# A change to a kernel

A Trainium2 kernel in raw Bass. Each change is traced through the code before it is run; then its result is given, and at the end why.

## The inputs

From the reference program:

~~~python
kernel_name = 'mk_xattn_ffn_d2_seqx_r4_87c2b9'
~~~

The reference program's inputs, by name, type and shape:

~~~text
x: float32 [16, 128, 256]
ctx_1024: float32 [16, 128, 256]
L0_xattn_w_q: float32 [256, 256]
L0_xattn_w_k: float32 [256, 256]
L0_xattn_w_v: float32 [256, 256]
L0_ffn_w12: float32 [8, 1024, 256]
L0_ffn_w3: float32 [8, 256, 512]
L0_ffn_gate_w: float32 [8, 256]
L1_xattn_Wk: float32 [16, 16]
L1_xattn_Wq: float32 [16, 16]
L1_xattn_Wv: float32 [16, 16]
L1_ffn_clip_x: float32 [1]
L1_ffn_clip_down: float32 [1]
L1_ffn_w_gate: float32 [704, 256]
L1_ffn_w_up: float32 [704, 256]
L1_ffn_w_down: float32 [256, 704]
~~~

## The kernel

This version passes the check below. Parts that the changes do not touch are left out, as marked.

~~~python
import concourse.bass as bass
from concourse import mybir
from contextlib import ExitStack
class Tile:
    def __init__(self, t, parity, half):
        self.t, self.p, self.half = t, parity, half
def steps(eng, count, stages, peel=2):
    lead = max(a for a, _ in stages)
    end = (count - lead) // 2 * 2
    def straight(first, last):
        for t in range(first, last):
            for ahead, step in stages:
                if 0 <= t + ahead < count:
                    step(Tile(t + ahead, (t + ahead) % 2, (t + ahead) // 2))
    straight(-lead, peel)
    with eng.Fori(peel // 2, end // 2) as i:
        for p in range(2):
            for ahead, step in stages:
                n = p + ahead
                step(Tile(i * 2 + n, n % 2, i + n // 2))
    straight(end, count)
def each(eng, count, body):
    body(0)
    with eng.Fori(1, count) as i:
        body(i)
def at_least(eng, sem, value):
    if not isinstance(value, int) or value > 0:
        eng.wait_ge(sem, value)
def block_program(nc, x, ctxT, wq0T, wk0T, wv0, experts, gate_wT, wk1, wq1, wv1_blocks,
                  clip_x, clip_down, w_gate, w_up, w_down, out):
    f32, f16, bf16, i32 = mybir.dt.float32, mybir.dt.float16, mybir.dt.bfloat16, mybir.dt.int32
    ALU, ACT, AX = mybir.AluOpType, mybir.ActivationFunctionType, mybir.AxisListType
    REDUCE_MAX = bass.bass_isa.ReduceOp.max
    P = 128
    T, S, D = x.shape
    DC = D // P
    E = gate_wT.shape[1]
    HALF = experts.shape[2]
    H = 2 * HALF * P // (3 * D)
    H2 = 2 * H
    HC = H // P
    TOPK = 2
    YB = 8
    NT = TOPK * T * S // P + E - 1
    DH = wk1.shape[0]
    NH = D // DH
    I = w_gate.shape[0]
    IC = -(-I // P)
    IROWS = [min(P, I - c * P) for c in range(IC)]
    BLK = 512
    NB = T * S // BLK
    EPS = 1e-5
    NEG = -1e30
    QMAX = 127.0
    MAGIC = 1.5 * 2.0 ** 23
    WS = 64.0
    SCALE0 = float(D) ** -0.5
    SCALE1 = float(DH) ** -0.5
    st = ExitStack()
    with st:
        def sb(name, shape, dt=f32):
            return st.enter_context(nc.sbuf_tensor(name, shape, dt))
        def sem(name):
            return st.enter_context(nc.semaphore(name))
        region_w = sb("region_w", [P, E * 2 * HALF])
        region_r = sb("region_r", [P, 6144])
        region_x = sb("region_x", [P, T * D])
        class Carve:
            def __init__(self, region, at=0):
                self.region, self.at = region, at
            def __call__(self, shape, dt=f32):
# ... lines 72 to 84 left out
        xs = sb("xs", [P, T, D])
        stat = sb("stat", [P, T, 6])
# ... lines 87 to 92 left out
        ones = sb("ones", [P, P])
        causal = sb("causal", [P, P])
        below = sb("below", [P, P])
        key8 = sb("key8", [P, T, E])
        tile_no_i = sb("tile_no_i", [P, NT], i32)
        tile_no = sb("tile_no", [P, NT])
        zero_row = sb("zero_row", [P, 2 * D], f16)
        bdv = sb("bdv", [P, P])
        bdq = sb("bdq", [P, P])
        bdq2 = sb("bdq2", [P, 2, P])
        blocks = sb("blocks", [P, P])
        wq1_s = sb("wq1_s", [DH, P])
        wk1_s = sb("wk1_s", [DH, P])
        gwT = sb("gwT", [P, DC, E])
        v1h = sb("v1h", [P, T, NH, DH + 1], f16)
        v1l = sb("v1l", [P, T, NH, DH + 1], f16)
# ... lines 109 to 112 left out
        take = Carve(region_r)
        wqT, wkT, wv, m0 = [take([DC, D]) for _ in range(4)]
        xn, xT, ctT = take([2, D]), take([2, D]), take([2, DC, P])
# ... lines 116 to 120 left out
        take = Carve(region_x)
        raw = take([2, HALF])
        take = Carve(region_x)
        rows = take([T, 2 * D], f16)
        take = Carve(region_w)
        w_high, w_low = take([2 * E, HALF], f16), take([2 * E, HALF], f16)
        def w12_of(w, e, c):
            return w[:, e * 2 + c, 0:H2]
        def w3_of(w, e, c):
            return w[:, e * 2 + c // 2, H2 + c % 2 * D:H2 + (c % 2 + 1) * D]
        take = Carve(region_r)
# ... lines 132 to 134 left out
        take = Carve(region_r)
        sil = take([2, BLK])
        hid = take([2, BLK])
        xgT = take([2, 2 * D], f16)
        hTh, hTl = take([2, BLK], f16), take([2, BLK], f16)
        y_out = take([2, D])
        take = Carve(region_r)
        y_in = take([YB, TOPK, D])
        take = Carve(region_w)
        q1 = take([2, 2, DC, P])
        k1s = take([2, DC, P])
        sc1, pr1 = take([2, 4 * P]), take([2, 4 * P])
        pTh, pTl = take([2, 4 * P], f16), take([2, 4 * P], f16)
        o1 = take([NH, DH])
        nm1 = sb("nm1", [P, 2, 4])
        rc1 = sb("rc1", [P, NH])
        take = Carve(region_r, 1536)
        wraw, wqb = take([2, IC, D]), take([2, IC, D], bf16)
        wdraw = sb("wdraw", [P, DC, I])
        wdqb = sb("wdqb", [P, DC, I], bf16)
        diag = sb("diag", [P, DC, P])
        take = Carve(region_w)
# ... lines 157 to 170 left out
        sig = sb("sig", [P, 4, 2])
# ... lines 172 to 175 left out
        rows_sent = nc.dram_tensor("rows_sent", [NT * P, 2 * D], f16).ap()
        rows_back = nc.dram_tensor("rows_back", [NT * P, D], f32).ap()
        ps = st.enter_context(nc.psum_tensor("ps", [P, 8, 512], f32))
        def bank(n):
            return ps[:, n, :]
# ... lines 181 to 184 left out
        ctx_loaded = [sem("ctx_loaded0"), sem("ctx_loaded1")]
        const_ready = sem("const_ready")
        pool_step = sem("pool_step")
        bd_zero = sem("bd_zero")
        dchain = sem("dchain")
        setup_done = sem("setup_done")
        bdq2_ready = sem("bdq2_ready")
        sig_exp = sem("sig_exp")
        sig_one = sem("sig_one")
        l1q_ready = sem("l1q_ready")
        l1t_done = sem("l1t_done")
        l1t_copied = sem("l1t_copied")
        ln_ve = sem("ln_ve")
# ... lines 198 to 200 left out
        folded, folded_c = sem("folded"), sem("folded_c")
# ... lines 202 to 212 left out
        m_tr, m_trc, m_u, m_s, m_h, m_ht, m_hh, m_hl, m_y, m_yc = [
            sem(n) for n in ("m_tr", "m_trc", "m_u", "m_s", "m_h", "m_ht", "m_hh", "m_hl", "m_y", "m_yc")]
        g_in = [sem(f"g_in{n}") for n in range(YB)]
        c_kin = [sem("c_kin0"), sem("c_kin1")]
        g_one, g_two, g_fin = sem("g_one"), sem("g_two"), sem("g_fin")
        st_done = sem("st_done")
        c_xn, c_tr, c_trc, c_q, c_qc, c_k = [
            sem(n) for n in ("c_xn", "c_tr", "c_trc", "c_q", "c_qc", "c_k")]
        c_s, c_nm, c_sm, c_e, c_t, c_tc, c_tl, c_v, c_fin, c_lk = [
            sem(n) for n in ("c_s", "c_nm", "c_sm", "c_e", "c_t", "c_tc", "c_tl", "c_v", "c_fin", "c_lk")]
        d_z, d_am, d_amr, d_sc, d_lk, d_q, d_qb, d_tr, d_trc = [
            sem(n) for n in ("d_z", "d_am", "d_amr", "d_sc", "d_lk", "d_q", "d_qb", "d_tr", "d_trc")]
        g_p, g_s, g_h, g_am = [sem(n) for n in ("g_p", "g_s", "g_h", "g_am")]
        e_am, e_amr, e_sc, e_a, e_c, e_q, e_y, e_o, e_lk, e_out0, e_out1 = [
# ... lines 227 to 231 left out
        NBD = P // DH
        NW = 2 * IC + DC
        def cols(t):
            return bass.ts(t, P)
        block = st.enter_context(nc.Block())
        @block.sync
        def _(sp):
            x_v = x.rearrange("b s d -> s b d")
            sp.dma_start(xs[:, 0:T // 2, :], x_v[:, 0:T // 2, :]).then_inc(x_loaded, 16)
            sp.dma_start(xs[:, T // 2:T, :], x_v[:, T // 2:T, :]).then_inc(x_loaded, 16)
            for dst, src in ((wqT, wq0T), (wkT, wk0T), (wv, wv0)):
                sp.dma_start(dst, src.rearrange("(c p) h -> p c h", p=P)).then_inc(w_loaded, 16)
            def load_tile(k):
                at_least(sp, a_s, k.t - 1)
                sp.dma_start(ctT[:, k.p, :, :],
                             ctxT[k.t, :, :].rearrange("(c p) s -> p c s", p=P)).then_inc(ctx_loaded[k.p], 16)
                at_least(sp, w_lo, k.t - 1)
                sp.dma_start(raw[:, k.p, :], experts[k.t, :, :]).then_inc(w_in[k.p], 16)
            steps(sp, T, [(2, load_tile)])
            sp.wait_ge(b_rc, T)
            full = I // P
            for n, src in enumerate((w_gate, w_up)):
                sp.dma_start(wraw[:, n, 0:full, :],
                             src[0:full * P, :].rearrange("(c p) d -> p c d", p=P)).then_inc(l1w_loaded, 16)
                sp.dma_start(wraw[0:I - full * P, n, full, :], src[full * P:I, :]).then_inc(l1w_loaded, 16)
            sp.dma_start(wdraw[:, :, :], w_down.rearrange("(c p) i -> p c i", p=P)).then_inc(l1w_loaded, 16)
            def rows_in(k):
                at_least(sp, m_tr, k.t - 1)
                sp.dma_start(xg_in[:, k.p, :], rows_sent[bass.ts(k.t, P), :]).then_inc(m_in[k.p], 16)
            def rows_out(k):
                sp.wait_ge(m_yc, k.t + 1)
                sp.dma_start(rows_back[bass.ts(k.t, P), :], y_out[:, k.p, :]).then_inc(m_back[k.p], 16)
            sp.wait_ge(sent, TOPK * T * 16)
            steps(sp, NT, [(3, rows_in), (0, rows_out)])
            def load_keys(k):
                if isinstance(k.t, int) and k.t == 0:
                    sp.wait_ge(m_y, NT)
                if not isinstance(k.t, int) or k.t >= 2:
                    sp.wait_ge(c_s, (k.t - 1) * 4)
                sp.dma_start(k1s[:, k.p, :, :],
                             ctxT[k.t, :, :].rearrange("(c p) s -> p c s", p=P)).then_inc(c_kin[k.p], 16)
            steps(sp, T, [(2, load_keys)])
            def store(k):
                sp.wait_ge(e_o, k.t + 1)
                sp.dma_start(out[k.t, :, :], oo[:, k.p, :]).then_inc(e_out[k.p], 16)
            steps(sp, T, [(0, store)])
            for p in range(2):
                sp.wait_ge(e_out[p], 16 * (T // 2))
        @block.gpsimd
        def _(pool):
            nc.gpsimd.memset(ident[:, :], 0.0).then_inc(pool_step, 1)
            nc.gpsimd.memset(causal[:, :], 0.0).then_inc(pool_step, 1)
            nc.gpsimd.memset(v1h[:, :, :, DH:DH + 1], 1.0)
            nc.gpsimd.memset(v1l[:, :, :, DH:DH + 1], 0.0)
            nc.gpsimd.memset(zero_row[:, :], 0.0).then_inc(zero_ready, 1)
            nc.gpsimd.memset(ones[:, :], 1.0).then_inc(pool_step, 1)
            for j in range(E):
                nc.gpsimd.memset(key8[:, :, j:j + 1], float(E - j))
# ... lines 290 to 305 left out
            nc.gpsimd.tensor_copy(ident_h[:, :], ident[:, :])
            nc.gpsimd.tensor_copy(ident_b[:, :], ident[:, :]).then_inc(const_ready, 1)
            pool.wait_ge(r_slot, 1)
            pool.wait_ge(zeroed, 16)
            for t in range(T):
                for j in range(TOPK):
# ... lines 312 to 315 left out
            for p in range(2):
                pool.wait_ge(m_back[p], 16 * ((NT + 1 - p) // 2))
            for t in range(T):
                if t >= YB:
                    pool.wait_ge(g_two, t - YB + 1)
                for j in range(TOPK):
                    pool.indirect_dma_start(
                        out=y_in[:, t % YB, j, :], in_=rows_back[:, :], out_offset=None,
                        in_offset=bass.IndirectOffsetOnAxis(ap=slot_i[:, t, j:j + 1], axis=0)
                    ).then_inc(g_in[t % YB], 16)
            pool.wait_ge(d_am, 1)
            nc.gpsimd.partition_all_reduce(am[:, 1:2], am[:, 0:1], P, REDUCE_MAX).then_inc(d_amr, 1)
            pool.wait_ge(e_am, 1)
            nc.gpsimd.partition_all_reduce(am[:, 5:6], am[:, 4:5], P, REDUCE_MAX).then_inc(e_amr, 1)
        @block.tensor
        def _(pe):
            mm = nc.tensor.matmul
            pe.wait_ge(const_ready, 1)
            pe.wait_ge(w_loaded, 48)
            pe.wait_ge(bd_loaded, 16 * 6)
            for m in range(DC):
                for c in range(DC):
                    mm(bank(0)[:, m * D:(m + 1) * D], wqT[:, c, m * P:(m + 1) * P], wkT[:, c, :],
                       start=(c == 0), stop=(c == DC - 1))
            mm(bank(1)[:, 0:P], wq1_s[:, :], wk1_s[:, :], start=True, stop=True).then_inc(folded, 1)
            pe.wait_ge(folded_c, 1)
            def transposes(k):
                pe.wait_ge(a_xn, k.t + 1)
                for c in range(DC):
                    last = nc.tensor.transpose(bank(0)[:, c * P:(c + 1) * P],
                                               xn[:, k.p, c * P:(c + 1) * P], ident[:, :])
                last.then_inc(a_tr, 1)
# ... lines 348 to 363 left out
            def scores(k):
                pe.wait_ge(a_qkc, k.t + 1)
                for c in range(DC):
                    last = mm(bank(6 + k.p)[:, D:D + P], gT[:, k.p, c * P:(c + 1) * P],
                              ctT[:, k.p, c, :], start=(c == 0), stop=(c == DC - 1))
                last.then_inc(a_s, 1)
            def prob_transpose(k):
                pe.wait_ge(a_e, k.t + 1)
                nc.tensor.transpose(bank(6 + k.p)[:, D + P:D + 2 * P], pr[:, k.p, :],
                                    ident[:, :]).then_inc(a_pt, 1)
            def attend(k):
                pe.wait_ge(a_ptc, k.t + 1)
                pe.wait_ge(a_vl, k.t + 1)
                mm(bank(4 + k.p)[:, 0:D], prT[:, k.p, :], v0[:, k.p, :], start=True,
                   stop=True).then_inc(a_o, 1)
            steps(pe, T, [(0, scores), (1, projections), (0, prob_transpose), (2, transposes), (0, attend)])
            pe.wait_ge(a_fin, T)
            def b_transposes(k):
                pe.wait_ge(b_xn, k.t + 1)
                for c in range(DC):
                    last = nc.tensor.transpose(bank(k.p)[:, c * P:(c + 1) * P],
                                               xn[:, k.p, c * P:(c + 1) * P], ident[:, :])
                last.then_inc(b_tr, 1)
            def router(k):
                pe.wait_ge(b_f, k.t + 1)
                at_least(pe, b_rc, k.t - 1)
                for c in range(DC):
                    last = mm(bank(2 + k.p)[:, 0:E], xT[:, k.p, c * P:(c + 1) * P], gwT[:, c, :],
                              start=(c == 0), stop=(c == DC - 1))
                last.then_inc(b_r, 1)
# ... lines 394 to 427 left out
            def m_transposes(k):
                pe.wait_ge(m_in[k.p], (k.half + 1) * 16)
                bk = bank(0).bitcast(f16)
                for c in range(2 * DC):
                    last = nc.tensor.transpose(bk[:, c * P:(c + 1) * P],
                                               xg_in[:, k.p, c * P:(c + 1) * P], ident_h[:, :])
                last.then_inc(m_tr, 1)
            def up(k):
                e = pe.value_load(tile_e[0:1, bass.ts(k.t, 1)], min_val=0, max_val=E - 1)
                pe.wait_ge(m_trc, k.t + 1)
                terms = [(a, w, c) for c in range(DC) for a, w in ((0, w_high), (0, w_low), (DC, w_high))]
                for n in range(2):
                    for m, (a, w, c) in enumerate(terms):
                        last = mm(bank(1 + 2 * k.p + n), xgT[:, k.p, (a + c) * P:(a + c + 1) * P],
                                  w12_of(w, e, c)[:, n * H:(n + 1) * H],
                                  start=(m == 0), stop=(m == len(terms) - 1))
                last.then_inc(m_u, 1)
            def h_transposes(k):
                pe.wait_ge(m_h, k.t + 1)
                for c in range(HC):
                    last = nc.tensor.transpose(bank(5)[:, c * P:(c + 1) * P],
                                               hid[:, k.p, c * P:(c + 1) * P], ident[:, :])
                last.then_inc(m_ht, 1)
            def down(k):
                e = pe.value_load(tile_e[0:1, bass.ts(k.t, 1)], min_val=0, max_val=E - 1)
                pe.wait_ge(m_hl, k.t + 1)
                terms = [(a, w, c) for c in range(HC) for a, w in ((hTh, w_high), (hTh, w_low), (hTl, w_high))]
                for m, (a, w, c) in enumerate(terms):
                    last = mm(bank(6 + k.p)[:, 0:D], a[:, k.p, c * P:(c + 1) * P], w3_of(w, e, c),
                              start=(m == 0), stop=(m == len(terms) - 1))
                last.then_inc(m_y, 1)
            pe.wait_ge(r_slot, 1)
            steps(pe, NT, [(1, up), (2, m_transposes), (0, down), (1, h_transposes)])
            def c_transposes(k):
                pe.wait_ge(c_xn, k.t + 1)
                for c in range(DC):
                    last = nc.tensor.transpose(bank(1)[:, c * P:(c + 1) * P],
                                               xn[:, 0, c * P:(c + 1) * P], ident[:, :])
                last.then_inc(c_tr, 1)
            def c_project(k):
                pe.wait_ge(c_trc, k.t + 1)
                for par in range(2):
                    last = mm(bank(1)[:, par * D:(par + 1) * D], bdq2[:, par, :], xT[:, 0, 0:D],
                              start=True, stop=True)
                last.then_inc(c_q, 1)
            def c_scores(s):
                def step(k):
                    if s == 0:
                        pe.wait_ge(c_qc, k.t + 1)
                        pe.wait_ge(c_kin[k.p], (k.half + 1) * 16)
                    for c in range(DC):
                        for par in range(2):
                            last = mm(bank(4 + s)[:, (2 * c + par) * P:(2 * c + par + 1) * P],
                                      q1[32 * s:32 * s + 32, k.p, par, c, :],
                                      k1s[32 * s:32 * s + 32, k.p, c, :], start=True, stop=True)
                    last.then_inc(c_s, 1)
                return step
            def c_ptrans(s):
                def step(k):
                    pe.wait_ge(c_e, k.t * 4 + (s + 1))
                    for j in range(4):
                        last = nc.tensor.transpose(bank(2 + s % 2)[:, j * P:(j + 1) * P],
                                                   pr1[:, s % 2, j * P:(j + 1) * P], ident[:, :])
                    last.then_inc(c_t, 1)
                return step
            def c_values(s):
                def step(k):
                    pe.wait_ge(c_tl, k.t * 4 + (s + 1))
                    if s == 0:
                        at_least(pe, c_fin, k.t)
                    for c in range(DC):
                        for par in range(2):
                            h = c * NBD + 2 * s + par
                            at = (2 * c + par) * P
                            terms = ((pTh, v1h), (pTh, v1l), (pTl, v1h))
                            for m, (a, v) in enumerate(terms):
                                last = mm(bank(0)[:, h * (DH + 1):(h + 1) * (DH + 1)],
                                          a[:, s % 2, at:at + P], v[:, k.t, h, :],
                                          start=(m == 0), stop=(m == len(terms) - 1))
                    last.then_inc(c_v, 1)
                return step
            pe.wait_ge(st_done, 1)
            stages = []
            for s in range(4):
# ... lines 512 to 519 left out
            def d_transposes(k):
                pe.wait_ge(d_qb, k.t + 1)
                at_least(pe, d_trc, k.t - 1)
                bk = bank(k.p).bitcast(bf16)
                for c in range(DC):
                    last = nc.tensor.transpose(bk[:, c * P:(c + 1) * P], zqb[:, k.p, c * P:(c + 1) * P],
                                               ident_b[:, :])
                last.then_inc(d_tr, 1)
# ... lines 528 to 530 left out
            def gate_up(b):
                for c in range(IC):
                    r = IROWS[c]
                    if c < IC - 1:
                        back = c - 1 if c == IC - 2 else c - 2
                        at_least(pe, g_h, b * IC + back if back > 0 else b * IC)
                    for w in range(2):
                        for dk in range(DC):
                            last = mm(ps[0:r, 2 * (c % 3) + w, :], wguT[:, w, dk, c * P:c * P + r],
                                      zqT[:, dk, bass.ts(b, BLK)], start=(dk == 0), stop=(dk == DC - 1))
                    last.then_inc(g_p, 1)
            each(pe, NB, gate_up)
            pe.wait_ge(g_am, NB * IC)
            def last_down(b):
                pe.wait_ge(e_q, (b + 1) * IC)
                for j in range(BLK // P):
                    at_least(pe, e_f, b * 4 + (j - 1))
                    for c in range(IC):
                        r = IROWS[c]
                        last = mm(bank(6 + j % 2)[:, 0:D], hq[0:r, c, j * P:(j + 1) * P], wdT[0:r, c, :],
                                  start=(c == 0), stop=(c == IC - 1))
                    last.then_inc(e_y, 1)
            each(pe, NB, last_down)
        @block.scalar
        def _(act):
# ... lines 556 to 568 left out
            def roots(n):
                act.wait_ge(ln_ve, n + 1)
                act.activation(root, var_eps, ACT.Sqrt).then_inc(ln_root, 1)
            roots(0)
            def transposed(k):
                act.wait_ge(a_tr, k.t + 1)
                at_least(act, a_qk, k.t - 1)
                act.copy(xT[:, k.p, :], bank(0)[:, 0:D]).then_inc(a_trc, 1)
            def qk_copy(k):
                act.wait_ge(a_qk, k.t + 1)
                act.copy(gT[:, k.p, :], bank(2 + k.p)[:, 0:D]).then_inc(a_qkc, 1)
            def v_copy(k):
                act.wait_ge(a_v, k.t + 1)
                act.copy(v0[:, k.p, :], bank(4 + k.p)[:, 0:D])
                act.copy(v1h[:, k.t, :, 0:DH],
                         bank(4 + k.p)[:, D:2 * D].rearrange("p (h e) -> p h e", e=DH)).then_inc(a_vc, 1)
            def exps(k):
                act.wait_ge(a_sm, k.t + 1)
                act.activation(pr[:, k.p, :], sc[:, k.p, :], ACT.Exp, bias=nmax[:, k.p:k.p + 1],
                               accum_out=psum_row[:, k.p:k.p + 1]).then_inc(a_e, 1)
            def pt_copy(k):
                act.wait_ge(a_pt, k.t + 1)
                act.copy(prT[:, k.p, :], bank(6 + k.p)[:, D + P:D + 2 * P]).then_inc(a_ptc, 1)
            act.wait_ge(const_ready, 1)
            nc.scalar.preload_act_table(ACT.Exp)
            def weights_high(k):
                act.wait_ge(w_in[k.p], (k.half + 1) * 16)
                act.mul(w_high[:, k.t, :], raw[:, k.p, :], WS).then_inc(w_hi, 1)
# ... lines 597 to 600 left out
            def b_high(k):
                act.wait_ge(b_xn, k.t + 1)
                act.copy(rows[:, k.t, 0:D], xn[:, k.p, :]).then_inc(b_hi, 1)
                act.wait_ge(b_tr, k.t + 1)
                at_least(act, b_r, k.t - 1)
                act.copy(xT[:, k.p, 0:D], bank(k.p)[:, 0:D]).then_inc(b_f, 1)
# ... lines 607 to 626 left out
            act.wait_ge(l1t_done, n + 1)
            act.copy(wdrow[:, :], bank(0)[:, 0:D]).then_inc(l1t_copied, 1)
            nc.scalar.preload_act_table(ACT.Silu)
            def m_tcopy(k):
                act.wait_ge(m_tr, k.t + 1)
                act.copy(xgT[:, k.p, :], bank(0).bitcast(f16)[:, 0:2 * D]).then_inc(m_trc, 1)
            def silu(k):
                act.wait_ge(m_u, k.t + 1)
                act.activation(sil[:, k.p, :], bank(1 + 2 * k.p), ACT.Silu, scale=1.0 / WS).then_inc(m_s, 1)
            def high(k):
                act.wait_ge(m_ht, k.t + 1)
                act.copy(hTh[:, k.p, :], bank(5)).then_inc(m_hh, 1)
            steps(act, NT, [(1, silu), (2, m_tcopy), (1, high)])
            roots(2)
            nc.scalar.preload_act_table(ACT.Exp)
            def c_xcopy(k):
                act.wait_ge(c_tr, k.t + 1)
                act.copy(xT[:, 0, 0:D], bank(1)[:, 0:D]).then_inc(c_trc, 1)
            def c_qcopy(k):
                act.wait_ge(c_q, k.t + 1)
                act.copy(q1[:, k.p, :, :, :].rearrange("p a c s -> p (a c s)"), bank(1)).then_inc(c_qc, 1)
            def c_exp(s):
                def step(k):
                    act.wait_ge(c_sm, k.t * 4 + (s + 1))
                    at_least(act, c_t, k.t * 4 + (s - 1))
                    act.activation(pr1[:, s % 2, :], sc1[:, s % 2, :], ACT.Exp).then_inc(c_e, 1)
                return step
            def c_ptcopy(s):
                def step(k):
                    act.wait_ge(c_t, k.t * 4 + (s + 1))
                    act.copy(pTh[:, s % 2, :], bank(2 + s % 2)).then_inc(c_tc, 1)
                return step
            stages = []
# ... lines 660 to 669 left out
            def z_int(k):
                act.wait_ge(d_q, k.t + 1)
                at_least(act, d_tr, k.t - 1)
                act.activation(zqb[:, k.p, :], zqa[:, k.p, :], ACT.Copy, bias=-MAGIC).then_inc(d_qb, 1)
            def z_tcopy(k):
                act.wait_ge(d_tr, k.t + 1)
                act.copy(zqT[:, :, cols(k.t)],
                         bank(k.p).bitcast(bf16)[:, 0:D].rearrange("p (c s) -> p c s", c=DC)).then_inc(d_trc, 1)
            steps(act, T, [(1, z_int), (0, z_tcopy)])
            def gate_silu(b):
                for c in range(IC):
                    r = IROWS[c]
                    act.wait_ge(g_p, b * IC + (c + 1))
                    at_least(act, g_h, b * IC + (c - 1))
                    act.activation(sil_g[0:r, c % 2, :], ps[0:r, 2 * (c % 3), :], ACT.Silu,
                                   scale=gu[0:r, 0, c:c + 1]).then_inc(g_s, 1)
            each(act, NB, gate_silu)
            act.wait_ge(e_sc, 1)
            def hidden_scale(b):
                for c in range(IC):
                    r = IROWS[c]
                    at_least(act, e_q, b * IC + (c - 1))
                    act.activation(hqa[0:r, c % 2, :], hs[0:r, c, bass.ts(b, BLK)], ACT.Copy,
                                   bias=MAGIC, scale=am[0:r, 7:8]).then_inc(e_a, 1)
            each(act, NB, hidden_scale)
        @block.vector
        def _(dve):
            chain = [0]
            def link(ins):
                chain[0] += 1
                ins.then_inc(dchain, 1)
                dve.wait_ge(dchain, chain[0])
            ts, tt, stt = nc.vector.tensor_scalar, nc.vector.tensor_tensor, nc.vector.scalar_tensor_tensor
            dve.wait_ge(const_ready, 1)
            dve.wait_ge(folded, 1)
            link(tt(bdq[:, :], bank(1)[:, 0:P], blocks[:, :], ALU.mult))
            link(nc.vector.memset(bdq2[:, :, :], 0.0))
            for par in range(2):
                v = bdq2[:, par, :].rearrange("p (g a e) -> p g a e", a=2, e=DH)[:, :, par, :]
                u = bdq[:, :].rearrange("p (g a e) -> p g a e", a=2, e=DH)[:, :, par, :]
                last = ts(v, u, SCALE1, None, ALU.mult)
            last.then_inc(bdq2_ready, 1)
            dve.wait_ge(sig_exp, 1)
            link(ts(sig[:, 1, :], sig[:, 0, :], 1.0, None, ALU.add))
            link(nc.vector.reciprocal(sig[:, 2, :], sig[:, 1, :]))
            def statistics(sem_name):
                with dve.Fori(0, T) as t:
                    last = nc.vector.bn_stats(stat[:, t, :], xs[:, t, :])
                    last.then_inc(sem_name, 1)
            def rstds(n, sem_name, count):
                dve.wait_ge(sem_name, count)
                me, mo, ve, vo = stat[:, :, 1], stat[:, :, 4], stat[:, :, 2], stat[:, :, 5]
                link(tt(ln_a, me, mo, ALU.add))
                link(ts(mean, ln_a, 0.5, None, ALU.mult))
                link(tt(ln_b, me, mo, ALU.subtract))
                link(tt(ln_c, ln_b, ln_b, ALU.mult))
                link(tt(ln_a, ve, vo, ALU.add))
                link(ts(ln_b, ln_a, 1.0 / D, EPS, ALU.mult, ALU.add))
                stt(var_eps, ln_c, 0.25, ln_b, ALU.mult, ALU.add).then_inc(ln_ve, 1)
                dve.wait_ge(ln_root, n + 1)
                link(nc.vector.reciprocal(rstd, root))
                link(tt(ln_a, rstd, rstd, ALU.mult))
                link(tt(ln_b, ln_a, var_eps, ALU.mult))
                link(ts(ln_c, ln_b, -0.5, 1.5, ALU.mult, ALU.add))
                link(tt(rstd, rstd, ln_c, ALU.mult))
            def normalise(dst, k):
                return ts(dst, xs[:, k.t, :], mean[:, cols1(k.t)], rstd[:, cols1(k.t)],
                          ALU.subtract, ALU.mult)
            def cols1(t):
                return bass.ts(t, 1)
            dve.wait_ge(x_loaded, 32)
            statistics(st0)
            rstds(0, st0, T)
            def a_norm(k):
                at_least(dve, a_tr, k.t - 1)
                normalise(xn[:, k.p, :], k).then_inc(a_xn, 1)
            def a_mask(k):
                dve.wait_ge(a_s, k.t + 1)
                stt(sc[:, k.p, :], bank(6 + k.p)[:, D:D + P], SCALE0, causal[:, :], ALU.mult,
                    ALU.add).then_inc(a_lk, 1)
                dve.wait_ge(a_lk, k.t + 1)
                nc.vector.tensor_reduce(nmax[:, k.p:k.p + 1], sc[:, k.p, :], axis=AX.X, op=ALU.max,
                                        negate=True).then_inc(a_sm, 1)
            def a_v_low(k):
                dve.wait_ge(a_vc, k.t + 1)
                tt(v1l[:, k.t, :, 0:DH], bank(4 + k.p)[:, D:2 * D].rearrange("p (h e) -> p h e", e=DH),
                   v1h[:, k.t, :, 0:DH], ALU.subtract).then_inc(a_vl, 1)
            def a_finish(k):
                dve.wait_ge(a_o, k.t + 1)
                nc.vector.reciprocal(prcp[:, k.p:k.p + 1], psum_row[:, k.p:k.p + 1]).then_inc(a_f1, 1)
                dve.wait_ge(a_f1, k.t + 1)
                stt(xs[:, k.t, :], bank(4 + k.p)[:, 0:D], prcp[:, k.p:k.p + 1], xs[:, k.t, :],
                    ALU.mult, ALU.add).then_inc(a_f2, 1)
                dve.wait_ge(a_f2, k.t + 1)
                nc.vector.bn_stats(stat[:, k.t, :], xs[:, k.t, :]).then_inc(a_fin, 1)
            def weights_low(k):
                dve.wait_ge(w_hi, k.t + 1)
                stt(w_low[:, k.t, :], raw[:, k.p, :], WS, w_high[:, k.t, :], ALU.mult,
                    ALU.subtract).then_inc(w_lo, 1)
            steps(dve, T, [(0, a_mask), (3, a_norm), (1, a_v_low), (0, a_finish), (0, weights_low)])
            rstds(1, a_fin, T)
            def b_norm(k):
                at_least(dve, b_tr, k.t - 1)
                at_least(dve, b_lo, k.t - 1)
                normalise(xn[:, k.p, :], k).then_inc(b_xn, 1)
            def b_route(k):
                dve.wait_ge(b_r, k.t + 1)
                nc.vector.tensor_copy(rsc[:, k.t, :], bank(2 + k.p)[:, 0:E]).then_inc(b_rc, 1)
            def b_low(k):
                dve.wait_ge(b_hi, k.t + 1)
                tt(rows[:, k.t, D:2 * D], xn[:, k.p, :], rows[:, k.t, 0:D], ALU.subtract).then_inc(b_lo, 1)
            steps(dve, T, [(1, b_norm), (0, b_low), (0, b_route)])
            def wide(v):
                return v.unsqueeze(2).to_broadcast([P, T, E])
# ... lines 784 to 787 left out
            def first_of(scores_ap, top, one):
                link(nc.vector.tensor_reduce(top, scores_ap, axis=AX.X, op=ALU.max))
                link(tt(hit, scores_ap, wide(top), ALU.is_equal))
                link(tt(hit, hit, key8[:, :, :], ALU.mult))
                link(nc.vector.tensor_reduce(pick, hit, axis=AX.X, op=ALU.max))
                link(tt(one, key8[:, :, :], wide(pick), ALU.is_equal))
# ... lines 794 to 803 left out
            def running(a, b, width, axis_slice):
                shift = 1
                while shift < width:
                    nc.vector.tensor_copy(axis_slice(b, 0, shift), axis_slice(a, 0, shift))
                    link(tt(axis_slice(b, shift, width), axis_slice(a, shift, width),
                            axis_slice(a, 0, width - shift), ALU.add))
                    a, b = b, a
                    shift *= 2
                return a, b
# ... lines 813 to 868 left out
            def hidden(k):
                dve.wait_ge(m_s, k.t + 1)
                stt(hid[:, k.p, :], bank(2 + 2 * k.p), 1.0 / WS, sil[:, k.p, :], ALU.mult,
                    ALU.mult).then_inc(m_h, 1)
            def low(k):
                dve.wait_ge(m_hh, k.t + 1)
                tt(hTl[:, k.p, :], bank(5), hTh[:, k.p, :], ALU.subtract).then_inc(m_hl, 1)
            def back(k):
                dve.wait_ge(m_y, k.t + 1)
                at_least(dve, m_back[k.p], k.half * 16)
                ts(y_out[:, k.p, :], bank(6 + k.p)[:, 0:D], 1.0 / WS, None, ALU.mult).then_inc(m_yc, 1)
            steps(dve, NT, [(1, hidden), (0, back), (1, low)])
            for t in range(T):
                p = t % YB
                dve.wait_ge(g_in[p], 32 * (t // YB + 1))
                stt(xs[:, t, :], y_in[:, p, 0, :], rs[:, 6, t:t + 1], xs[:, t, :], ALU.mult,
                    ALU.add).then_inc(g_one, 1)
                dve.wait_ge(g_one, t + 1)
                stt(xs[:, t, :], y_in[:, p, 1, :], rs[:, 7, t:t + 1], xs[:, t, :], ALU.mult,
                    ALU.add).then_inc(g_two, 1)
            dve.wait_ge(g_two, T)
            statistics(st2)
            rstds(2, st2, T)
            nc.vector.memset(rc1[:, :], 0.0).then_inc(st_done, 1)
            def c_norm(k):
                at_least(dve, c_tr, k.t)
                normalise(xn[:, 0, :], k).then_inc(c_xn, 1)
            def c_shift(s):
                def step(k):
                    b4 = bank(4 + s).rearrange("p (h s) -> p h s", h=4)
                    o4 = sc1[:, s % 2, :].rearrange("p (h s) -> p h s", h=4)
                    dve.wait_ge(c_s, k.t * 4 + (s + 1))
                    at_least(dve, c_e, k.t * 4 + (s - 1))
                    nc.vector.tensor_reduce(nm1[:, s % 2, :], b4, axis=AX.X, op=ALU.max,
                                            negate=True).then_inc(c_nm, 1)
                    dve.wait_ge(c_nm, k.t * 4 + (s + 1))
                    tt(o4, b4, nm1[:, s % 2, :].unsqueeze(2).to_broadcast([P, 4, P]),
                       ALU.add).then_inc(c_sm, 1)
                return step
            def c_low(s):
                def step(k):
                    dve.wait_ge(c_tc, k.t * 4 + (s + 1))
                    tt(pTl[:, s % 2, :], bank(2 + s % 2), pTh[:, s % 2, :], ALU.subtract).then_inc(c_tl, 1)
                return step
            def c_finish(k):
                dve.wait_ge(c_v, k.t * 4 + 4)
                o = bank(0)[:, 0:NH * (DH + 1)].rearrange("p (h e) -> p h e", e=DH + 1)
                nc.vector.reciprocal(rc1[:, :], o[:, :, DH]).then_inc(c_f1, 1)
                dve.wait_ge(c_f1, k.t + 1)
                tt(o1[:, :, :], o[:, :, 0:DH], rc1[:, :].unsqueeze(2).to_broadcast([P, NH, DH]),
                   ALU.mult).then_inc(c_f2, 1)
                dve.wait_ge(c_f2, k.t + 1)
                tt(xs[:, k.t, :], xs[:, k.t, :], o1[:, :, :].rearrange("p h e -> p (h e)"),
                   ALU.add).then_inc(c_f3, 1)
                dve.wait_ge(c_f3, k.t + 1)
                nc.vector.bn_stats(stat[:, k.t, :], xs[:, k.t, :]).then_inc(c_fin, 1)
            stages = []
            for s in range(4):
                if s == 0:
                    stages.append((2, c_norm))
                stages.append(((s + 1) // 4, c_low((s + 1) % 4)))
                stages.append(((s + 3) // 4, c_shift((s + 3) % 4)))
            stages.append((0, c_finish))
            steps(dve, T, stages)
            rstds(3, c_fin, T)
            z = region_w[:, 0:T * D].rearrange("p (t d) -> p t d", d=D)
            with dve.Fori(0, T) as t:
                ts(z[:, t, :], xs[:, t, :], mean[:, cols1(t)], rstd[:, cols1(t)], ALU.subtract,
                   ALU.mult).then_inc(d_z, 1)
                dve.wait_ge(d_z, t + 1)
                nc.vector.tensor_reduce(zam[:, cols1(t)], z[:, t, :], axis=AX.X, op=ALU.max,
                                        apply_absolute_value=True).then_inc(d_lk, 1)
            dve.wait_ge(d_lk, T)
            nc.vector.tensor_reduce(am[:, 0:1], zam[:, :], axis=AX.X, op=ALU.max).then_inc(d_am, 1)
            dve.wait_ge(d_amr, 1)
            link(ts(am[:, 2:3], am[:, 1:2], sig[:, 2, 0:1], 1.0 / QMAX, ALU.mult, ALU.mult))
            link(nc.vector.reciprocal(am[:, 3:4], am[:, 2:3]))
            link(ts(gu[:, :, :].rearrange("p w c -> p (w c)"), wsc[:, 0:2 * IC], am[:, 2:3], None, ALU.mult))
            def z_quant(k):
                at_least(dve, d_qb, k.t - 1)
                ts(zqa[:, k.p, :], z[:, k.t, :], am[:, 3:4], MAGIC, ALU.mult, ALU.add).then_inc(d_sc, 1)
                dve.wait_ge(d_sc, k.t + 1)
                ts(zqa[:, k.p, :], zqa[:, k.p, :], MAGIC + QMAX, MAGIC - QMAX - 1.0, ALU.min,
                   ALU.max).then_inc(d_q, 1)
# ... lines 953 to 993 left out
def kernel(**inputs):
# ... lines 995 to 998 left out
    def blocks(w, n):
        d = w.shape[0]
        out = _np.zeros((n * d, n * d), w.dtype)
        for i in range(n):
            out[i * d:(i + 1) * d, i * d:(i + 1) * d] = w.T
        return out
    P = 128
    w12, w3 = _np.asarray(inputs['L0_ffn_w12']), _np.asarray(inputs['L0_ffn_w3'])
    E, H2, D = w12.shape
# ... lines 1008 to 1011 left out
    laid = {
# ... lines 1013 to 1019 left out
        'wk1': _np.tile(inputs['L1_xattn_Wk'], (1, heads)),
        'wq1': _np.tile(inputs['L1_xattn_Wq'], (1, heads)),
# ... lines 1022 to 1030 left out
    for name, value in laid.items():
        a = _np.ascontiguousarray(value)
        arrays[f"in_{name}"] = a
        args.append(nc.dram_tensor(f"in_{name}", a.shape, _mybir.dt.from_np(a.dtype), kind="ExternalInput").ap())
    shape = inputs['x'].shape
    res = nc.dram_tensor("out_x", shape, _mybir.dt.float32, kind="ExternalOutput").ap()
# ... lines 1037 to 1040 left out
~~~

## The check

Each version is built for the chip and then run in the instruction-level simulator with its race detector on. The run must end, and the outputs must be finite and agree with the reference within bounds. A version can fail by a data race, a semaphore race, a deadlock, NaN or inf, wrong values, a read of memory that it has not written, or a refusal by the build. The simulator fills memory that was never written with NaN and refuses most reads of bytes that still belong to an earlier tile. The race detector takes semaphore waits and drains, with what follows from them, as order. Queue order serves between TensorE's matmuls and transposes, except in the row-tile case below; on another engine it does not order a compute instruction's write after an earlier compute instruction's read, whatever the distance. It also counts as data races, when nothing orders them, two engines on one PSUM bank and 32-partition quadrant, reads included; two matmuls from different row tiles of one tiling mode into one bank and quadrant; and two Pool instructions in which different Q7 cores both read or both write the same 16 partitions, the cores being counted from each operand's start partition. A wait on an engine's compute instruction covers its earlier compute instructions. Most reads of SBUF or PSUM bytes last written under another tensor's name are refused, padding included.

## Change 1, to the kernel above

~~~diff
--- before.py
+++ after.py
@@ -56,6 +56,7 @@
     WS = 64.0
     SCALE0 = float(D) ** -0.5
     SCALE1 = float(DH) ** -0.5
+    BIASED = (1, 3)
     st = ExitStack()
     with st:
         def sb(name, shape, dt=f32):
@@ -98,8 +99,8 @@
         tile_no = sb("tile_no", [P, NT])
         zero_row = sb("zero_row", [P, 2 * D], f16)
         bdv = sb("bdv", [P, P])
-        bdq = sb("bdq", [P, P])
-        bdq2 = sb("bdq2", [P, 2, P])
+        bdqs = sb("bdqs", [P, P])
+        parity = sb("parity", [P, 2])
         blocks = sb("blocks", [P, P])
         wq1_s = sb("wq1_s", [DH, P])
         wk1_s = sb("wk1_s", [DH, P])
@@ -141,12 +142,15 @@
         take = Carve(region_r)
         y_in = take([YB, TOPK, D])
         take = Carve(region_w)
-        q1 = take([2, 2, DC, P])
         k1s = take([2, DC, P])
+        qh, ql = take([2, DC, P], f16), take([2, DC, P], f16)
+        kh, kl = take([2, DC, 2, P], f16), take([2, DC, 2, P], f16)
+        khl = [take([2, DC, P], f16) for _ in range(2)]
+        vch, vcl = take([2, NH, DH + 1], f16), take([2, NH, DH + 1], f16)
         sc1, pr1 = take([2, 4 * P]), take([2, 4 * P])
         pTh, pTl = take([2, 4 * P], f16), take([2, 4 * P], f16)
         o1 = take([NH, DH])
-        nm1 = sb("nm1", [P, 2, 4])
+        nm1 = sb("nm1", [P, 4, 4])
         rc1 = sb("rc1", [P, NH])
         take = Carve(region_r, 1536)
         wraw, wqb = take([2, IC, D]), take([2, IC, D], bf16)
@@ -188,7 +192,6 @@
         bd_zero = sem("bd_zero")
         dchain = sem("dchain")
         setup_done = sem("setup_done")
-        bdq2_ready = sem("bdq2_ready")
         sig_exp = sem("sig_exp")
         sig_one = sem("sig_one")
         l1q_ready = sem("l1q_ready")
@@ -216,8 +219,8 @@
         c_kin = [sem("c_kin0"), sem("c_kin1")]
         g_one, g_two, g_fin = sem("g_one"), sem("g_two"), sem("g_fin")
         st_done = sem("st_done")
-        c_xn, c_tr, c_trc, c_q, c_qc, c_k = [
-            sem(n) for n in ("c_xn", "c_tr", "c_trc", "c_q", "c_qc", "c_k")]
+        c_xn, c_tr, c_trc, c_q, c_qc, c_ql, c_kh, c_kl, c_k = [
+            sem(n) for n in ("c_xn", "c_tr", "c_trc", "c_q", "c_qc", "c_ql", "c_kh", "c_kl", "c_k")]
         c_s, c_nm, c_sm, c_e, c_t, c_tc, c_tl, c_v, c_fin, c_lk = [
             sem(n) for n in ("c_s", "c_nm", "c_sm", "c_e", "c_t", "c_tc", "c_tl", "c_v", "c_fin", "c_lk")]
         d_z, d_am, d_amr, d_sc, d_lk, d_q, d_qb, d_tr, d_trc = [
@@ -266,8 +269,7 @@
             def load_keys(k):
                 if isinstance(k.t, int) and k.t == 0:
                     sp.wait_ge(m_y, NT)
-                if not isinstance(k.t, int) or k.t >= 2:
-                    sp.wait_ge(c_s, (k.t - 1) * 4)
+                at_least(sp, c_k, k.t - 1)
                 sp.dma_start(k1s[:, k.p, :, :],
                              ctxT[k.t, :, :].rearrange("(c p) s -> p c s", p=P)).then_inc(c_kin[k.p], 16)
             steps(sp, T, [(2, load_keys)])
@@ -323,6 +325,30 @@
                         out=y_in[:, t % YB, j, :], in_=rows_back[:, :], out_offset=None,
                         in_offset=bass.IndirectOffsetOnAxis(ap=slot_i[:, t, j:j + 1], axis=0)
                     ).then_inc(g_in[t % YB], 16)
+            def operands(k):
+                pool.wait_ge(c_kin[k.p], (k.half + 1) * 16)
+                if isinstance(k.t, int) and k.t < 2:
+                    pool.wait_ge(m_y, NT)
+                else:
+                    pool.wait_ge(c_v, (k.t - 1) * 4)
+                at_least(pool, c_k, k.t - 1)
+                nc.gpsimd.tensor_tensor(khl[k.p][:, 0, :, :], k1s[:, k.p, :, :],
+                                        ones[:, :].unsqueeze(1).to_broadcast([P, DC, P]),
+                                        ALU.mult).then_inc(c_kh, 1)
+                nc.gpsimd.tensor_copy(vch[:, k.p, :, :], v1h[:, k.t, :, :])
+                nc.gpsimd.tensor_copy(vcl[:, k.p, :, :], v1l[:, k.t, :, :])
+                pool.wait_ge(c_kh, k.t + 1)
+                nc.gpsimd.tensor_tensor(khl[k.p][:, 1, :, :], k1s[:, k.p, :, :], khl[k.p][:, 0, :, :],
+                                        ALU.subtract).then_inc(c_kl, 1)
+                pool.wait_ge(c_kl, k.t + 1)
+                for n, to in enumerate((kh, kl)):
+                    for par in range(2):
+                        ins = nc.gpsimd.tensor_tensor(
+                            to[:, k.p, :, par, :], khl[k.p][:, n, :, :],
+                            parity[:, par:par + 1].unsqueeze(2).to_broadcast([P, DC, P]), ALU.mult)
+                ins.then_inc(c_k, 1)
+            pool.wait_ge(st_done, 1)
+            steps(pool, T, [(0, operands)])
             pool.wait_ge(d_am, 1)
             nc.gpsimd.partition_all_reduce(am[:, 1:2], am[:, 0:1], P, REDUCE_MAX).then_inc(d_amr, 1)
             pool.wait_ge(e_am, 1)
@@ -466,20 +492,20 @@
                 last.then_inc(c_tr, 1)
             def c_project(k):
                 pe.wait_ge(c_trc, k.t + 1)
-                for par in range(2):
-                    last = mm(bank(1)[:, par * D:(par + 1) * D], bdq2[:, par, :], xT[:, 0, 0:D],
-                              start=True, stop=True)
+                last = mm(bank(1)[:, 0:D], bdqs[:, :], xT[:, 0, 0:D], start=True, stop=True)
                 last.then_inc(c_q, 1)
             def c_scores(s):
                 def step(k):
                     if s == 0:
-                        pe.wait_ge(c_qc, k.t + 1)
-                        pe.wait_ge(c_kin[k.p], (k.half + 1) * 16)
+                        pe.wait_ge(c_ql, k.t + 1)
+                        pe.wait_ge(c_k, k.t + 1)
+                    strip = slice(32 * s, 32 * s + 32)
                     for c in range(DC):
-                        for par in range(2):
-                            last = mm(bank(4 + s)[:, (2 * c + par) * P:(2 * c + par + 1) * P],
-                                      q1[32 * s:32 * s + 32, k.p, par, c, :],
-                                      k1s[32 * s:32 * s + 32, k.p, c, :], start=True, stop=True)
+                        terms = ((qh, kh), (qh, kl), (ql, kh))
+                        for m, (a, b) in enumerate(terms):
+                            last = mm(bank(4 + s)[:, 2 * c * P:(2 * c + 2) * P], a[strip, k.p, c, :],
+                                      b[strip, k.p, c, :, :].rearrange("p a s -> p (a s)"),
+                                      start=(m == 0), stop=(m == len(terms) - 1))
                     last.then_inc(c_s, 1)
                 return step
             def c_ptrans(s):
@@ -499,10 +525,10 @@
                         for par in range(2):
                             h = c * NBD + 2 * s + par
                             at = (2 * c + par) * P
-                            terms = ((pTh, v1h), (pTh, v1l), (pTl, v1h))
+                            terms = ((pTh, vch), (pTh, vcl), (pTl, vch))
                             for m, (a, v) in enumerate(terms):
                                 last = mm(bank(0)[:, h * (DH + 1):(h + 1) * (DH + 1)],
-                                          a[:, s % 2, at:at + P], v[:, k.t, h, :],
+                                          a[:, s % 2, at:at + P], v[:, k.p, h, :],
                                           start=(m == 0), stop=(m == len(terms) - 1))
                     last.then_inc(c_v, 1)
                 return step
@@ -644,12 +670,19 @@
                 act.copy(xT[:, 0, 0:D], bank(1)[:, 0:D]).then_inc(c_trc, 1)
             def c_qcopy(k):
                 act.wait_ge(c_q, k.t + 1)
-                act.copy(q1[:, k.p, :, :, :].rearrange("p a c s -> p (a c s)"), bank(1)).then_inc(c_qc, 1)
+                act.copy(qh[:, k.p, :, :].rearrange("p c s -> p (c s)"), bank(1)[:, 0:D]).then_inc(c_qc, 1)
             def c_exp(s):
                 def step(k):
                     act.wait_ge(c_sm, k.t * 4 + (s + 1))
                     at_least(act, c_t, k.t * 4 + (s - 1))
-                    act.activation(pr1[:, s % 2, :], sc1[:, s % 2, :], ACT.Exp).then_inc(c_e, 1)
+                    if s in BIASED:
+                        for j in range(4):
+                            last = act.activation(pr1[:, s % 2, j * P:(j + 1) * P],
+                                                  bank(4 + s)[:, j * P:(j + 1) * P], ACT.Exp,
+                                                  bias=nm1[:, s, j:j + 1])
+                    else:
+                        last = act.activation(pr1[:, s % 2, :], sc1[:, s % 2, :], ACT.Exp)
+                    last.then_inc(c_e, 1)
                 return step
             def c_ptcopy(s):
                 def step(k):
@@ -700,22 +733,11 @@
                 ins.then_inc(dchain, 1)
                 dve.wait_ge(dchain, chain[0])
             ts, tt, stt = nc.vector.tensor_scalar, nc.vector.tensor_tensor, nc.vector.scalar_tensor_tensor
-            dve.wait_ge(const_ready, 1)
-            dve.wait_ge(folded, 1)
-            link(tt(bdq[:, :], bank(1)[:, 0:P], blocks[:, :], ALU.mult))
-            link(nc.vector.memset(bdq2[:, :, :], 0.0))
-            for par in range(2):
-                v = bdq2[:, par, :].rearrange("p (g a e) -> p g a e", a=2, e=DH)[:, :, par, :]
-                u = bdq[:, :].rearrange("p (g a e) -> p g a e", a=2, e=DH)[:, :, par, :]
-                last = ts(v, u, SCALE1, None, ALU.mult)
-            last.then_inc(bdq2_ready, 1)
-            dve.wait_ge(sig_exp, 1)
-            link(ts(sig[:, 1, :], sig[:, 0, :], 1.0, None, ALU.add))
-            link(nc.vector.reciprocal(sig[:, 2, :], sig[:, 1, :]))
             def statistics(sem_name):
-                with dve.Fori(0, T) as t:
-                    last = nc.vector.bn_stats(stat[:, t, :], xs[:, t, :])
-                    last.then_inc(sem_name, 1)
+                with dve.Fori(0, T // 4) as q:
+                    for i in range(4):
+                        t = q * 4 + i
+                        nc.vector.bn_stats(stat[:, t, :], xs[:, t, :]).then_inc(sem_name, 1)
             def rstds(n, sem_name, count):
                 dve.wait_ge(sem_name, count)
                 me, mo, ve, vo = stat[:, :, 1], stat[:, :, 4], stat[:, :, 2], stat[:, :, 5]
@@ -739,6 +761,15 @@
                 return bass.ts(t, 1)
             dve.wait_ge(x_loaded, 32)
             statistics(st0)
+            dve.wait_ge(const_ready, 1)
+            dve.wait_ge(folded, 1)
+            stt(bdqs[:, :], bank(1)[:, 0:P], SCALE1, blocks[:, :], ALU.mult, ALU.mult)
+            nc.vector.tensor_reduce(parity[:, :],
+                                    blocks[:, :].rearrange("p (g a e) -> p a g e", a=2, e=DH)[:, :, :, 0],
+                                    axis=AX.X, op=ALU.max)
+            dve.wait_ge(sig_exp, 1)
+            link(ts(sig[:, 1, :], sig[:, 0, :], 1.0, None, ALU.add))
+            link(nc.vector.reciprocal(sig[:, 2, :], sig[:, 1, :]))
             rstds(0, st0, T)
             def a_norm(k):
                 at_least(dve, a_tr, k.t - 1)
@@ -898,11 +929,17 @@
                     b4 = bank(4 + s).rearrange("p (h s) -> p h s", h=4)
                     o4 = sc1[:, s % 2, :].rearrange("p (h s) -> p h s", h=4)
                     dve.wait_ge(c_s, k.t * 4 + (s + 1))
+                    if s in BIASED:
+                        at_least(dve, c_e, k.t * 4 + (s - 3))
+                        nc.vector.tensor_reduce(nm1[:, s, :], b4, axis=AX.X, op=ALU.max,
+                                                negate=True).then_inc(c_sm, 1)
+                        return
                     at_least(dve, c_e, k.t * 4 + (s - 1))
-                    nc.vector.tensor_reduce(nm1[:, s % 2, :], b4, axis=AX.X, op=ALU.max,
+                    nc.vector.tensor_reduce(nm1[:, s, :], b4, axis=AX.X, op=ALU.max,
                                             negate=True).then_inc(c_nm, 1)
-                    dve.wait_ge(c_nm, k.t * 4 + (s + 1))
-                    tt(o4, b4, nm1[:, s % 2, :].unsqueeze(2).to_broadcast([P, 4, P]),
+                    shifted = [g for g in range(4) if g not in BIASED]
+                    dve.wait_ge(c_nm, k.t * len(shifted) + (shifted.index(s) + 1))
+                    tt(o4, b4, nm1[:, s, :].unsqueeze(2).to_broadcast([P, 4, P]),
                        ALU.add).then_inc(c_sm, 1)
                 return step
             def c_low(s):
@@ -910,6 +947,10 @@
                     dve.wait_ge(c_tc, k.t * 4 + (s + 1))
                     tt(pTl[:, s % 2, :], bank(2 + s % 2), pTh[:, s % 2, :], ALU.subtract).then_inc(c_tl, 1)
                 return step
+            def c_qlow(k):
+                dve.wait_ge(c_qc, k.t + 1)
+                tt(ql[:, k.p, :, :].rearrange("p c s -> p (c s)"), bank(1)[:, 0:D],
+                   qh[:, k.p, :, :].rearrange("p c s -> p (c s)"), ALU.subtract).then_inc(c_ql, 1)
             def c_finish(k):
                 dve.wait_ge(c_v, k.t * 4 + 4)
                 o = bank(0)[:, 0:NH * (DH + 1)].rearrange("p (h e) -> p h e", e=DH + 1)
@@ -928,6 +969,8 @@
                     stages.append((2, c_norm))
                 stages.append(((s + 1) // 4, c_low((s + 1) % 4)))
                 stages.append(((s + 3) // 4, c_shift((s + 3) % 4)))
+                if s == 3:
+                    stages.append((2, c_qlow))
             stages.append((0, c_finish))
             steps(dve, T, stages)
             rstds(3, c_fin, T)
~~~

### Trace

1. Hunks, in order.
- `BIASED = (1, 3)`: a constant naming two of the four strips.
- `bdq`, `bdq2` become `bdqs` [P,P] and `parity` [P,2].
- The `region_w` carve: `q1` goes; `qh/ql`, `kh/kl`, `khl`, `vch/vcl` (f16) come; `nm1` becomes [P,4,4].
- Semaphores: `bdq2_ready` goes; `c_ql`, `c_kh`, `c_kl` come, and `c_k` gets a use.
- `load_keys` waits on `c_k` instead of `c_s`.
- Pool: a new stage `operands`.
- PE: `c_project` is one matmul into bank 1; `c_scores` has three f16 terms into banks 4..7; `c_values` reads `vch/vcl`.
- ACT: `c_qcopy` writes `qh`; `c_exp` reads PSUM for strips 1 and 3.
- DVE: setup moves behind `statistics(st0)`; `statistics` is unrolled by four; `c_shift` splits in two; `c_qlow` is new.

2. Sizes. `BLK = 512` for `hid` with `hid[:, k.p, c * P:...]`, and `n * H` columns into one bank, give H = 512. `w3_of` ends at H2 + 2D. HALF = 3H*D/256 by the formula. D = 256 fits (old bank 1 use was 2*D = 512), so DC = 2 and HALF = 1536. Strips of 32 holding two heads give DH = 16, NBD = 8, NH = 16. `w_high[:, k.t, :]` with 2E slots gives T = 2E, and `if t >= YB` points to T above 8, so E = 8 and T = 16 are likely. The new carve in 4-byte words is 512 + 512 + 1024 + 512 + 544 + 2048 + 1024 + 256 = 6432. `region_w` has E*2*HALF = 24576 words at E = 8 and 12288 at E = 4. It fits. The named tensors shrink overall.

3. Setup on DVE. Is bank 1 still intact when `stt(bdqs...)` reads it after `statistics(st0)`? PE writes it with the `folded` increment, waits `folded_c`, and its first later work is `transposes`, which waits `a_xn`. That comes from `a_norm`, later on DVE than the new `stt`. The `stt` has one PSUM input. `blocks` is made on Pool ahead of `const_ready`, which DVE waits for before the `stt`. The wait on `const_ready` therefore covers it.

4. `bdq2_ready` is deleted. No printed line waits on it, and the diff changes none of the left-out lines, where a remaining use would be an undefined name. For `bdqs`, PE waits `st_done`, which DVE increments far later; Pool waits the same for `parity`. Both writers are covered as earlier DVE instructions.

5. `parity`: the view "p a g e" with e = 0 reduced over g gives max over g of `blocks[p, (2g+a)*16]`, which is 1 when (p // 16) % 2 == a, assuming a 0/1 block mask as the old product implies. The old code masked output columns of the projection, that is, partitions of q; the new code masks the same partitions of k. The contraction in a strip is unchanged.

6. `statistics`: q runs 0..T/4-1 and t = 4q + i. NB = T*S//512 with S = 128 already needs T divisible by four. Each `bn_stats` adds one, so `st0` reaches T.

7. Pool `operands`, first trips. t = 0: waits `c_kin[0]` 16 and `m_y` NT, writes `khl[0]`, `vch/vcl` slot 0. The old weights in those bytes were last read by PE under `m_y`. `c_kh` 1 precedes the subtraction, `c_kl` 1 precedes the four products, and the last increments `c_k` to 1. t = 1 is the same in slot 1. Middle trip t = 6: waits `c_kin[0]` 64, `c_v` 20 (tiles 0..4 finished, so slot 0's `kh` and `vch` are read out), `c_k` 5 (tile 4's `khl` reads finished). Last trip t = 15: `c_v` 56, tile 13 done. No operand lies in PSUM, and all start at partition 0, so each core stays on its own partitions.

8. Are `v1h` and `v1l` complete when Pool copies them? ACT and DVE wrote them under `a_vc` and `a_vl`, and DVE's `st_done` follows. Pool's own memsets of the last column precede `const_ready`, which DVE waited for before `st_done`. Ordered.

9. `load_keys`: tile t into slot t % 2 waits `c_k` t-1, so tile t-2's operands are finished and no longer read `k1s`. t = 2 waits 1. Because that load follows Pool's pass over the earlier `c_kin` wait, no two loads of one slot are in flight.

10. `c_scores`: `a[strip, k.p, c, :]` is [32,128] f16, and the moving operand is [32, 256] in order (parity, key). The output columns 2cP..(2c+2)P match (2c+par)*P. Each group of three finishes before the next group's start in that bank, so clearing bits of the bank loses no open sum (the Trainium skill, "PSUM — Partial Sum Buffer"). Strip s only writes bank 4+s, so row tiles do not share a bank here.

11. Bank 1 has a second reader, `c_qlow`. Could `c_transposes(k+1)` overwrite it first? PE waits `c_xn` k+2, incremented by `c_norm(k+1)`. On DVE the iteration order is norm(t+2), ..., qlow(t+2), finish(t), then norm(t+3). The wait on `c_xn` therefore covers qlow of the previous tile, which itself waited for ACT's `c_qc`. ACT and DVE reads of bank 1 are serial by `c_qc`. `ql` is written after `c_q`, like `qh`, with the same slot reuse order.

12. Does `c_qlow` close a cycle? DVE iteration t blocks on `c_qc` t+3 before finish(t). This needs PE's projection of t+2, which needs norm(t+2), first in the iteration. A cycle would need PE to place `c_values(0)` of t+1, which waits `c_fin` t+1, ahead of that projection. The PE and ACT stage lists are left out; DVE's own list has the norm two tiles ahead and the finishing of t in iteration t, which gives no such order. Likewise `c_scores(0)` of t+1 needs `c_k` t+2, hence `c_v` 4t, tile t-1's values. finish(t-1) lies in iteration t-1, so values of t-1 naturally belong to PE's previous iteration. No cycle appears from the printed lines.

13. `c_shift` for s = 1, t = 5: waits `c_s` 22 and `c_e` 18 (exp of strip 1, tile 4), writes `nm1[:, 1]`, and `c_sm` becomes 22. ACT waits 22, reads bank 5 and `nm1[:, 1, j]`, writes `pr1` slot 1 in four pieces, and the last increments `c_e`. PE's transpose waits `c_e` 22, and the next tile's scores into bank 5 must follow it on PE, as the unsynchronised reuse already required. DVE and ACT reads of bank 5 are separated by `c_sm`.

14. Strips 0 and 2: `c_nm` rises twice per tile; t = 5, s = 2 waits 12, which is the count after that reduce. Both use `sc1` slot 0. At s = 2 the wait `c_e` 4t+1 covers exp of strip 0; at s = 0 the wait 4t-1 covers exp of strip 2 in the previous tile. These waits also cover DVE's earlier read of `nm1[:, s]`, because ACT's exponent waited a later `c_sm`.

15. Leaving the phase: z writes `region_w` words 0..T*D after `c_fin` T. Pool's last reads are under `c_k` T, which PE waited for before scoring the last tile. `partition_all_reduce` comes later on Pool, waiting `d_am`. No inversion.

16. Precision: high plus low f16 keeps about 22 bits of q and k, and the dropped low-low product is near 2^-22. Exp of score plus negated maximum equals the old form up to rounding, and cannot overflow.

17. Weighing: no fault is found in the printed lines. The riskiest access is DVE's new read of bank 1, closed by `c_norm` preceding `c_transposes` through `c_xn`. The remaining doubt is the unseen PE and ACT stage order, where a wrong order would deadlock. The forecast is a pass.

Verdict before the run: it passes the check (chance of passing: 82 in 100).

### Result

The version passed the check.

## Why change 1 passed

A near version failed with a data race:

~~~text
RaceCondition: Single-core race (core 0)
WRITE(region_w) without proper synchronization with prior op READ(region_w) which is Pool instruction #98, but this WRITE is only synchronized with Pool instructions through #96.
Prior Instruction I-492 :  PL TensorScalarPtr out=[dt.float16@region_w_set+2176:[[49152, 128], [256, 2], [1, 128]]] in=[dt.float16@region_w_set+4096:[[49152, 128], [1, 256]], dt.float32@parity_set+1:[[2, 128], [1, 1]]] op0=AluOpType.mult reverse0=False op1=AluOpType.bypass reverse1=False apply_transpose=False is_tensor_scalar_addr=False is_scalar_tensor_tensor=False is_tensor_tensor_scan=False negate_second_output=False 
[cut]
~~~

From that version to this one:

~~~diff
--- before.py
+++ after.py
@@ -146,5 +146,5 @@
         qh, ql = take([2, DC, P], f16), take([2, DC, P], f16)
         kh, kl = take([2, DC, 2, P], f16), take([2, DC, 2, P], f16)
-        khl = take([2, DC, P], f16)
+        khl = [take([2, DC, P], f16) for _ in range(2)]
         vch, vcl = take([2, NH, DH + 1], f16), take([2, NH, DH + 1], f16)
         sc1, pr1 = take([2, 4 * P]), take([2, 4 * P])
@@ -332,15 +332,19 @@
                 else:
                     pool.wait_ge(c_v, (k.t - 1) * 4)
-                nc.gpsimd.tensor_copy(khl[:, 0, :, :], k1s[:, k.p, :, :]).then_inc(c_kh, 1)
+                at_least(pool, c_k, k.t - 1)
+                nc.gpsimd.tensor_tensor(khl[k.p][:, 0, :, :], k1s[:, k.p, :, :],
+                                        ones[:, :].unsqueeze(1).to_broadcast([P, DC, P]),
+                                        ALU.mult).then_inc(c_kh, 1)
                 nc.gpsimd.tensor_copy(vch[:, k.p, :, :], v1h[:, k.t, :, :])
                 nc.gpsimd.tensor_copy(vcl[:, k.p, :, :], v1l[:, k.t, :, :])
                 pool.wait_ge(c_kh, k.t + 1)
-                nc.gpsimd.tensor_tensor(khl[:, 1, :, :], k1s[:, k.p, :, :], khl[:, 0, :, :],
+                nc.gpsimd.tensor_tensor(khl[k.p][:, 1, :, :], k1s[:, k.p, :, :], khl[k.p][:, 0, :, :],
                                         ALU.subtract).then_inc(c_kl, 1)
                 pool.wait_ge(c_kl, k.t + 1)
                 for n, to in enumerate((kh, kl)):
                     for par in range(2):
-                        ins = nc.gpsimd.tensor_scalar(to[:, k.p, :, par, :], khl[:, n, :, :],
-                                                      parity[:, par:par + 1], None, ALU.mult)
+                        ins = nc.gpsimd.tensor_tensor(
+                            to[:, k.p, :, par, :], khl[k.p][:, n, :, :],
+                            parity[:, par:par + 1].unsqueeze(2).to_broadcast([P, DC, P]), ALU.mult)
                 ins.then_inc(c_k, 1)
             pool.wait_ge(st_done, 1)
~~~

The place most likely to break is Pool's `khl` scratch, rewritten each tile. In the near version it was one buffer, `khl = take([2, DC, P], f16)`, the 2 being high and low halves. The message's read is at f16 offset 4096 of `region_w`. Summing the carve (`k1s` 1024, `qh` and `ql` 1024, `kh` 1024, `kl` 1024) puts `khl[:, 0]` there, and the output at 2176 is `kh` slot 0, parity 1: the second of tile 0's four products. The unnamed write is likely tile 1's `tensor_copy` into `khl[:, 0, :, :]`. It is ordered only through #96, likely the subtraction carrying `c_kl`; Pool had not waited on the products.

The rule comes from the check: queue order on Pool does not order a write after an earlier read.

This version takes one `khl` per slot, so tile 1 writes other bytes. Tile t reuses tile t-2's buffer after `at_least(pool, c_k, k.t - 1)`; tile 6 waits for 5, covering tile 4's products. From tile 2 on, `pool.wait_ge(c_v, (k.t - 1) * 4)` already implies that, since PE waits `c_k` before scoring. The second buffer decides.

On a chip (not run) each Q7 core takes its own share in turn, so that reuse likely does no harm.

The trace in hindsight. The forecast was right. Step 7 decided it: it read `khl` per slot and closed its reuse with "`c_k` 5 (tile 4's `khl` reads finished)", which recounts correctly. Its carve sum of 6432 words recounts, and the message's row of 49152 f16 confirms 24576 words. Step 17 named bank 1 as riskiest, while the run shows `khl` was the tight place. Steps 11, 12 and 13 leaned on the left-out PE and ACT stage order, steps 3 and 5 on the unseen lines that make `blocks`, and step 4 on unseen lines not using `bdq2_ready`. The pass settles the deadlock doubt of step 12 and the missing name in step 4, in the simulator.

To carry over. When a Pool loop gains a scratch buffer, check for each rewrite which wait covers the last instruction that read it, not just the last one that wrote it.
